# A change to a kernel

A Trainium2 kernel in Tile. Each change is traced through the code before it is run; then its result is given, and at the end why.

## The inputs

From the reference program:

~~~python
kernel_name = 'mk_prb_d2_jaxref_r8_2dc23b'
~~~

The reference program's inputs, by name, type and shape:

~~~text
L0_attn_x: float32 [4, 1024, 128]
L0_attn_Wq: float32 [128, 128]
L0_attn_bq: float32 [128]
L0_attn_Wkv: float32 [16, 128]
L0_attn_bkv: float32 [16]
L0_attn_Wo: float32 [128, 128]
L0_attn_bo: float32 [128]
L0_ffn_q_w: float32 [1024, 128]
L0_ffn_k_w: float32 [1024, 128]
L0_ffn_v_w: float32 [64, 128, 128]
L0_ffn_o_w: float32 [64, 128, 128]
L0_ffn_sel_v_w: float32 [64, 128]
L0_ffn_sel_o_w: float32 [64, 128]
L0_ffn_route_scale: float32 [1]
L1_attn_Wq: float32 [128, 128]
L1_attn_bq: float32 [128]
L1_attn_Wk: float32 [128, 128]
L1_attn_bk: float32 [128]
L1_attn_Wv: float32 [128, 128]
L1_attn_bv: float32 [128]
L1_attn_Wo: float32 [128, 128]
L1_attn_bo: float32 [128]
L1_attn_proj: float32 [16, 64, 8]
L1_ffn_gate_w: float32 [128, 8]
L1_ffn_gate_b: float32 [8]
L1_ffn_w1: float32 [8, 128, 512]
L1_ffn_b1: float32 [8, 512]
L1_ffn_w2: float32 [8, 512, 128]
L1_ffn_b2: float32 [8, 128]
L1_ffn_ws1: float32 [128, 512]
L1_ffn_bs1: float32 [512]
L1_ffn_ws2: float32 [512, 128]
L1_ffn_bs2: float32 [128]
~~~

## The kernel

This version passes the check below. Parts that the changes do not touch are left out, as marked.

~~~python
from contextlib import ExitStack
import concourse.bass as bass
import concourse.tile as tile
from concourse import bass_isa, mybir
from concourse.bass import ds, ts
from concourse.masks import make_identity, make_upper_triangular
from concourse._compat import with_exitstack
F32 = mybir.dt.float32
I32 = mybir.dt.int32
BF16 = mybir.dt.bfloat16
AF = mybir.ActivationFunctionType
ALU = mybir.AluOpType
AX = mybir.AxisListType
PSUM = bass.MemoryType.PSUM
P = 128
B, T, D = 4, 1024, 128
NT = T // P
EPS_LN = 1e-5
NH, HD = 16, 8
NG = NH // 4
NPART = 3
NPAIR = NPART * NPART * HD
NSTACK = NPAIR + NPART
# ... lines 24 to 29 stand in the diff
EPS_FEAT, EPS_DEN = 1e-4, 1e-2
ME, MH = 8, 512
MHC = MH // P
TC = 512
MB = 256
SLOTS = B * T
NBLK = 2 * SLOTS // MB + ME - 1
PER = SLOTS // MB
ROW = D + 2
def bcast(ap, n):
    ap = ap.unsqueeze(len(ap.shape))
    return ap.to_broadcast(list(ap.shape[:-1]) + [n])
@with_exitstack
def two_layers(ctx: ExitStack, tc: tile.TileContext, a: dict, out: bass.AP):
    nc = tc.nc
# ... lines 45 to 51 stand in the diff
    def fixed(shape, name):
        return const.tile(shape, F32, tag=name, name=name)
    x = [fixed([P, NT, D], f"x{b}") for b in range(B)]
    def load_x(b):
        nc.sync.dma_start(x[b], a["x"][b].rearrange("(n p) d -> p n d", p=P))
    load_x(0)
    ident = fixed([P, P], "ident")
    make_identity(nc, ident)
    identb = const.tile([P, P], BF16, tag="identb", name="identb")
    nc.vector.tensor_copy(identb, ident)
    eps_ln = fixed([P, 1], "eps_ln")
    nc.gpsimd.memset(eps_ln, EPS_LN)
    first = fixed([P, SE], "first")
    for e in range(SE):
        nc.gpsimd.memset(first[:, e : e + 1], float(SE - e))
    sel = fixed([P, 2 * SH * SE], "sel")
    nc.sync.dma_start(sel[:, 0 : SH * SE], a["sel_vT"])
    nc.sync.dma_start(sel[:, SH * SE :], a["sel_oT"])
    rs = fixed([P, 1], "rs")
    nc.sync.dma_start(rs, a["route_scale"].unsqueeze(0).to_broadcast([P, 1]))
    wq0 = fixed([P, D], "wq0")
    nc.sync.dma_start(wq0, a["Wq0T"])
    bq0 = fixed([P, 1], "bq0")
# ... lines 75 to 98 left out
    bv0 = fixed([P, HD], "bv0")
    nc.sync.dma_start(bv0, a["bkv0"][HD : 2 * HD].unsqueeze(0).to_broadcast([P, HD]))
    wo0 = fixed([P, D], "wo0")
    nc.sync.dma_start(wo0, a["Wo0T"])
    bo0 = fixed([P, D], "bo0")
    nc.sync.dma_start(bo0, a["bo0"].unsqueeze(0).to_broadcast([P, D]))
    xnT = [fixed([P, T], f"xnT{b}") for b in range(B)]
    gw = fixed([P, ME], "gw")
    gb = fixed([P, ME], "gb")
    NB = ME + 2
    comb = fixed([P, B, NT, NB], "comb")
    nc.gpsimd.memset(comb[:, :, :, ME:NB], 1.0)
    share = fixed([P, 2, B, NT], "share")
    before_me = fixed([P, P], "before_me")
    make_upper_triangular(nc, before_me, 1.0, diag=False)
    all_ones = fixed([P, P], "all_ones")
    nc.gpsimd.memset(all_ones, 1.0)
    begin = fixed([P, ME], "begin")
    nc.vector.tensor_scalar(begin, first, -float(SLOTS), float(SLOTS * SE), ALU.mult, ALU.add)
    filled = fixed([P, ME], "filled")
    nc.vector.tensor_copy(filled, begin)
    hbm = ctx.enter_context(tc.tile_pool(name="hbm", bufs=1, space=bass.MemoryType.DRAM))
    NSLOT = ME * SLOTS + 2 * P
    sorted_x = hbm.tile([NSLOT, ROW], F32, tag="sorted_x", name="sorted_x")
# ... lines 123 to 128 stand in the diff
    nc.gpsimd.iota(number, pattern=[[1, 2]], base=B * T, channel_multiplier=2)
    nc.vector.tensor_scalar(
        nobody[:, :, D].bitcast(I32), number, B * T + P - 1, None, ALU.bitwise_and
    )
    def clear():
        for to, full, n in (
            (sorted_x.rearrange("(n p k) d -> p n (k d)", p=P, k=2),
             nobody.rearrange("p k d -> p (k d)"), NSLOT // (2 * P)),
            (sums[0].rearrange("(n p) d -> p n d", p=P), nobody[:, 0, 0:D], B * NT + 1),
            (sums[1].rearrange("(n p) d -> p n d", p=P), nobody[:, 0, 0:D], B * NT + 1),
        ):
            for k in range(0, n, 8):
                m = min(8, n - k)
                nc.sync.dma_start(
                    to[:, k : k + m], full.unsqueeze(1).to_broadcast([P, m, full.shape[-1]])
                )
# ... lines 145 to 163 stand in the diff
                    xn[:, c, :], x[b][:, n, :], mv[:, n, 0:1], rstd[:, n : n + 1],
                    ALU.subtract, ALU.mult,
                )
            yield
            pt = small(f"lnT{layer}_{b}_{q}")
            for c in range(4):
                nc.tensor.transpose(pt[:, ts(c, P)], xn[:, c, :], ident)
            nc.scalar.copy(xnT[b][:, ts(q, 512)], pt)
            yield
    def top_two(pool, v, groups, low, name, found, ohs=(None, None)):
        def new(n, shape):
            return pool.tile(shape, F32, tag="top_" + n, name=f"{name}_{n}")
        full = [P, groups, SE]
        fb = first.unsqueeze(1).to_broadcast(full)
        for k in range(2):
            m = new(f"m{k}", [P, groups])
            oh = new(f"oh{k}", full) if ohs[k] is None else ohs[k]
            r = new("r", [P, groups])
            nc.vector.tensor_reduce(m, v, axis=AX.X, op=ALU.max)
            nc.vector.tensor_tensor(oh, v, bcast(m, SE), ALU.is_equal)
            nc.vector.tensor_tensor(oh, oh, fb, ALU.mult)
            nc.vector.tensor_reduce(r, oh, axis=AX.X, op=ALU.max)
            nc.vector.tensor_tensor(oh, oh, bcast(r, SE), ALU.is_equal)
            if k == 0:
                nc.vector.scalar_tensor_tensor(v, oh, low, v, ALU.mult, ALU.add)
            found += [m, oh]
            yield
    def weigh(dst, oh0, w0, oh1, w1):
        nc.gpsimd.tensor_tensor(oh0, oh0, bcast(w0, SE), ALU.mult)
        nc.gpsimd.tensor_tensor(oh1, oh1, bcast(w1, SE), ALU.mult)
        nc.gpsimd.tensor_tensor(dst, oh0, oh1, ALU.add)
    def router(b):
# ... lines 196 to 207 left out
        m0, oh0, m1, oh1 = found
        mask = rt.tile([P, NT, ME], F32, tag="mask", name=f"mask{b}")
        nc.vector.tensor_tensor(mask, oh0, oh1, ALU.add)
        yield
        pc = small(f"before{b}")
        for k, m in enumerate((before_me, all_ones)):
            nc.tensor.matmul(
                pc[:, ts(k, NT * ME)], lhsT=m, rhs=mask.rearrange("p n e -> p (n e)"),
                start=True, stop=True,
            )
        pcv = pc[:, 0 : 2 * NT * ME].rearrange("p (k n e) -> p k n e", k=2, n=NT)
        for n in range(NT):
            nc.vector.tensor_tensor(mask[:, n, :], pcv[:, 0, n, :], filled, ALU.add)
            nc.vector.tensor_tensor(filled, pcv[:, 1, n, :], filled, ALU.add)
        slot = rt.tile([P, 2, NT], F32, tag="slot", name=f"slot{b}")
        for k, oh in enumerate((oh0, oh1)):
            to = rt.tile([P, NT, ME], F32, tag="to", name=f"to{b}_{k}")
            nc.vector.tensor_tensor(to, oh, mask, ALU.mult)
            nc.vector.tensor_reduce(slot[:, k, :], to, axis=AX.X, op=ALU.add)
        at_slot = rt.tile([P, 2, NT], I32, tag="at_slot", name=f"at_slot{b}")
        nc.vector.tensor_copy(at_slot, slot)
        ex = rt.tile([P, NT], F32, tag="ex", name=f"ex{b}")
        nc.vector.tensor_tensor(ex, m1, m0, ALU.subtract)
        nc.scalar.activation(ex, ex, AF.Exp)
        nc.vector.tensor_scalar(m0, ex, 1.0, None, ALU.add)
        nc.vector.reciprocal(share[:, 0, b, :], m0)
# ... lines 234 to 240 stand in the diff
                nc.vector.tensor_scalar(
                    xn[:, 0:D], x[b][:, n, :], mv[:, n, 0:1], rstd[:, n : n + 1],
                    ALU.subtract, ALU.mult,
                )
                i = b * NT + n
                nc.gpsimd.tensor_copy(xn[:, D : D + 1].bitcast(I32), token[:, i : i + 1])
                nc.gpsimd.tensor_copy(xn[:, D + 1 : ROW], share[:, k, b, n : n + 1])
                nc.gpsimd.indirect_dma_start(
                    out=sorted_x[:, :],
                    out_offset=bass.IndirectOffsetOnAxis(ap=at_slot[:, k, n : n + 1], axis=0),
                    in_=xn[:, :], in_offset=None,
# ... lines 252 to 254 left out
    with ExitStack() as l0:
        pre = l0.enter_context(tc.tile_pool(name="pre0", bufs=1))
        wst = l0.enter_context(tc.tile_pool(name="wst", bufs=2))
        sw = l0.enter_context(tc.tile_pool(name="sw", bufs=2))
        at = l0.enter_context(tc.tile_pool(name="at", bufs=2))
        dram = l0.enter_context(tc.tile_pool(name="dram", bufs=2, space=bass.MemoryType.DRAM))
        def switch_gates(b):
            pr = sw.tile([P, NT, 2 * SH * SE], F32, tag="ps", name=f"pr{b}")
            for q in range(NT // 4):
                pl = small(f"pl{b}_{q}")
                for c in range(4):
                    nc.tensor.matmul(
                        pl[:, ts(c, P)], lhsT=xnT[b][:, ts(4 * q + c, P)], rhs=sel,
# ... lines 268 to 275 left out
            ng = NT * 2 * SH
            v = pr.rearrange("p n (g e) -> p (n g) e", e=SE)
            found = []
            gates[b] = pre.tile([P, NT, 2 * SH * SE], F32, tag="gates", name=f"gates{b}", bufs=2)
            to = gates[b].rearrange("p n (g e) -> p (n g) e", e=SE)
            oh1 = sw.tile([P, SE, P], F32, tag="gs", name=f"g_oh1{b}", bufs=3)
# ... lines 282 to 287 stand in the diff
            nc.vector.reciprocal(den, den)
            nc.vector.tensor_scalar(den, den, rs, None, ALU.mult)
# ... lines 290 to 299 stand in the diff
            qf = at.tile([P, T], F32, tag="f0", name=f"qf0_{b}", bufs=1)
            for c in range(2):
                ps = small(f"q0ps{b}_{c}")
                nc.tensor.matmul(
                    ps, lhsT=wq0, rhs=xnT[b][:, ts(c, 512)], start=True, stop=True
                )
                nc.vector.tensor_scalar(
                    qf[:, ts(c, 512)], ps, bq0, SCALING, ALU.add, ALU.mult
                )
            yield
            qd = dram.tile([NPART, P, T], BF16, tag="qd0", name=f"qd0_{b}")
# ... lines 311 to 317 stand in the diff
            kf = at.tile([P, T], F32, tag="f0", name=f"kf0_{b}", bufs=1)[0:NSTACK, :]
            ks = at.tile([NSTACK, T], BF16, tag="ks0", name=f"ks0_{b}")
            for c in range(2):
                ps = small(f"k0ps{b}_{c}")
                nc.tensor.matmul(
                    ps[0:NSTACK, :], lhsT=wk0, rhs=xnT[b][:, ts(c, 512)], start=True, stop=True
# ... lines 324 to 329 left out
            for k in range(NPART - 1):
                nc.vector.scalar_tensor_tensor(
                    kf, ks, keep[:, k : k + 1], kf, ALU.mult, ALU.add
# ... lines 333 to 335 left out
            va = at.tile([P, NT, 32], F32, tag="va0", name=f"va0_{b}")
# ... lines 337 to 339 left out
            for n in range(NT):
                nc.tensor.matmul(
                    ps[:, ts(n, HD)], lhsT=xnT[b][:, ts(n, P)], rhs=wv0, start=True, stop=True
# ... lines 343 to 362 left out
        def mqa_maxima(b, g):
# ... lines 364 to 391 left out
            for c in range(2):
                pt = small(f"nmT{b}_{g}_{c}")
# ... lines 394 to 399 left out
                nc.vector.tensor_copy(nmT[:, ts(c, 512)], pt[0 : NPART * 4, :])
            for j in range(NPART):
                nc.sync.dma_start(qs[NPAIR + j : NPAIR + j + 1], nmT[4 * j : 4 * j + 4, :])
        def mqa_values(b, g):
            _, ks, va, ob = state[b]
            qs = queries.pop((b, g))
            yield
            for c in range(2):
                ov = accum(f"ov{b}_{g}_{c}")
                ready = []
                def weigh_values():
                    for kt, pTs in ready:
                        for i, pT in enumerate(pTs):
                            nc.tensor.matmul(
                                ov[32 * i : 32 * i + 32, :], lhsT=va[:, kt, :], rhs=pT,
                                start=(kt == 0), stop=(kt == NT - 1),
                            )
                    ready.clear()
                for kt in range(NT):
                    pTs = []
                    for i in range(4):
                        sc = small(f"sT{b}_{g}_{c}_{kt}_{i}")
                        nc.tensor.matmul(
                            sc, lhsT=ks[:, ts(kt, P)], rhs=qs[:, i, ts(c, 512)],
# ... lines 424 to 430 stand in the diff
                        if i % 2:
                            yield
                    if kt % 2 == 0:
                        weigh_values()
# ... lines 435 to 441 stand in the diff
                for k in range(4):
                    nc.tensor.transpose(pt[:, ts(k, P)], os_[:, ts(k, P)], ident)
                pv = pt.rearrange("p (k i s) -> p k i s", i=4, s=32)
                rc = at.tile([P, 4, 4], F32, tag="rc0", name=f"rc0_{b}_{g}_{c}")
                nc.vector.reciprocal(rc, pv[:, :, :, HD])
                for s in range(2):
                    rows = slice(64 * s, 64 * s + 64)
                    to = ob[:, ts(g, 4), ts(c, 8), :].rearrange("u i (k s) d -> u s k i d", s=2)
                    nc.vector.tensor_tensor(
                        to[:, s], pv[rows, :, :, 0:HD], bcast(rc[rows], HD), ALU.mult
                    )
        def mqa_out(b):
            ob = state.pop(b)[3]
            yield
            aT = at.tile([P, 64, NH], F32, tag="f0", name=f"aT0_{b}", bufs=1)
            for q in range(2):
                pt = small(f"aTp{b}_{q}")
                for k in range(8):
                    nc.tensor.transpose(
                        pt[:, ts(k, 64)], ob[:, 8 * q + k, :, :].rearrange("u h d -> u (h d)"),
                        ident[0:64, 0:64],
                    )
                nc.vector.tensor_copy(
                    aT[:, :, ts(q, 8)].rearrange("c u h -> c h u"),
                    pt.rearrange("c (h u) -> c h u", u=64),
# ... lines 467 to 469 left out
            for q in range(2):
                po = small(f"o0p{b}_{q}")
                for c in range(4):
                    nc.tensor.matmul(
                        po[:, ts(c, P)], lhsT=aTf[:, ts(4 * q + c, P)], rhs=wo0,
                        start=True, stop=True,
                    )
                xs = x[b][:, ts(q, 4), :].rearrange("p n d -> p (n d)")
                nc.vector.tensor_tensor(xs, xs, po, ALU.add)
                yield
# ... lines 480 to 486 stand in the diff
            for r in range(len(groups) + 1):
                sub = []
                if r > 1 and groups[r - 2][1] == NG - 1:
                    sub.append(mqa_out(groups[r - 2][0]))
                if r > 0:
                    sub.append(mqa_values(*groups[r - 1]))
                if r < len(groups):
                    b, g = groups[r]
                    if g == NG - 1 and b + 1 < B:
                        while b + 1 not in rows:
                            yield
                        sub.append(mqa_prepare(b + 1))
                    elif g < NG - 1:
                        mqa_load(b, g + 1)
                    sub.append(mqa_maxima(b, g))
                while sub:
                    for it in list(sub):
                        if next(it, sub) is sub:
                            sub.remove(it)
                    yield
            yield from mqa_out(B - 1)
        gates = {}
        qkm = pre.tile([P, SH, P], F32, tag="qkm", name="qkm")
# ... lines 510 to 525 stand in the diff
            qk = unit.pop((u, "qk"))
# ... lines 527 to 533 stand in the diff
            nc.tensor.matmul(
                pa[:, 0:P], lhsT=qkT[:, 0:P], rhs=qkT[:, P : 2 * P], start=True, stop=True
            )
# ... lines 537 to 543 stand in the diff
                    ps, lhsT=qkm[:, h, :], rhs=xnT[b][:, ts(c, 512)], start=True, stop=True
                )
                nc.scalar.copy(qT[:, ts(c, 512)], ps)
            unit[u, "q"] = qT
        def add_experts(g):
            nc.gpsimd.tensor_tensor(g[:, 0:4, :], g[:, 0:4, :], g[:, 4:8, :], ALU.add)
            nc.gpsimd.tensor_tensor(g[:, 0:2, :], g[:, 0:2, :], g[:, 2:4, :], ALU.add)
        def switch_values(u, n):
            b, h = divmod(u, SH)
            if n == 0:
                unit[u, "v"] = sw.tile([P, NT, P], F32, tag="vs", name=f"vs{u}")
            v = unit[u, "v"]
            g = sw.tile([P, SE, P], F32, tag="gs", name=f"gv{u}_{n}", bufs=3)
# ... lines 557 to 563 stand in the diff
                    g[:, ts(c, 4), :], pv.rearrange("p (e c) -> p e c", e=4),
                    bcast(gates[b][:, n, ds(h * SE + 4 * c, 4)], P), ALU.mult,
# ... lines 566 to 571 stand in the diff
            p = sw.tile([P, T], F32, tag="ps", name=f"ps{u}_{n}")
            for c in range(2):
                sc = small(f"ss{u}_{n}_{c}")
                nc.tensor.matmul(
                    sc, lhsT=qT[:, ts(n, P)], rhs=xnT[b][:, ts(c, 512)], start=True, stop=True
                )
                nc.scalar.copy(p[:, ts(c, 512)], sc)
            nm = sw.tile([P, 1], F32, tag="nms", name=f"nms{u}_{n}")
            nc.vector.tensor_reduce(nm, p, axis=AX.X, op=ALU.max, negate=True)
            sm = sw.tile([P, 1], F32, tag="sms", name=f"sms{u}_{n}", bufs=2 * NT)
            nc.scalar.activation(p, p, AF.Exp, bias=nm, accum_out=sm)
            unit[u, "p", n], unit[u, "sum", n] = p, sm
        def switch_transpose(u, n):
            qg, qt = divmod(n, 4)
            if qt == 0:
                unit[u, "pT", qg] = sw.tile(
                    [P, NT, 512], F32, tag="pTs", name=f"pTs{u}_{qg}", bufs=1
                )
            p, pT = unit.pop((u, "p", n)), unit[u, "pT", qg]
            for k4 in range(2):
                pt = small(f"pTp{u}_{n}_{k4}")
                for k in range(4):
                    nc.tensor.transpose(pt[:, ts(k, P)], p[:, ts(4 * k4 + k, P)], ident)
                dst = pT[:, ts(k4, 4), ts(qt, P)]
                src = pt.rearrange("p (k q) -> p k q", k=4)
                if k4 == 0:
                    nc.vector.tensor_copy(dst, src)
                else:
                    nc.scalar.copy(dst, src)
        def switch_context(u, qg):
            pT, v = unit.pop((u, "pT", qg)), unit[u, "v"]
            cp = accum(f"cp{u}_{qg}")
            for kt in range(NT):
                nc.tensor.matmul(
# ... lines 606 to 612 stand in the diff
            b, h = divmod(u, SH)
            qg, qt = divmod(n, 4)
            cT, sm = unit[u, "c", qg], unit.pop((u, "sum", n))
            nc.vector.reciprocal(sm, sm)
            go = sw.tile([P, SE], F32, tag="go", name=f"go{u}_{n}")
            nc.vector.tensor_scalar(
                go, gates[b][:, n, ds((SH + h) * SE, SE)], sm, None, ALU.mult
            )
            g = sw.tile([P, SE, P], F32, tag="gs", name=f"g_o{u}_{n}", bufs=3)
            for c in range(2):
                po = small(f"po{u}_{n}_{c}")
                nc.tensor.matmul(
                    po, lhsT=cT[:, ts(qt, P)], rhs=unit[u, "w"][1][:, ts(c, 512)],
                    start=True, stop=True,
                )
                nc.vector.tensor_tensor(
                    g[:, ts(c, 4), :], po.rearrange("p (e c) -> p e c", e=4),
                    bcast(go[:, ts(c, 4)], P), ALU.mult,
                )
            add_experts(g)
# ... lines 633 to 653 stand in the diff
        prepared = mqa_prepare(0)
# ... lines 655 to 660 stand in the diff
        aside = None
        for u in range(U + 1):
            b, h = divmod(u, SH)
            for n in range(NT):
                def attend(share):
                    nonlocal credit
                    credit += share * PACE[n]
                    while credit >= 1.0:
# ... lines 669 to 671 left out
                if u == 0 and n < 4:
                    next(gates_0, None)
                    next(gates_0, None)
                    next(prepared, None)
                    next(prepared, None)
                    if n == 3:
                        run(gates_0)
                        run(prepared)
                if u == 0 and n == 0:
                    switch_load(1)
                elif n == 5 and u + 2 < U and u > 0 or u == 0 and n == 7:
                    switch_load(u + 2 if u else 2)
                if u < U:
                    switch_softmax(u, n)
                if u > 0 or n >= 4:
                    attend(0.4)
                if n > 0 and u < U:
                    switch_transpose(u, n - 1)
                elif n == 0 and u > 0:
                    switch_transpose(u - 1, NT - 1)
                if u > 0 and 1 <= n <= 3:
                    switch_output(u - 1, n + 3)
                    if n == 3:
                        switch_output(u - 1, NT - 1)
                elif u < U and n >= 5:
                    switch_output(u, n - 5)
                    if n == 7:
# ... lines 699 to 715 stand in the diff
                    switch_context(u - 1, 1)
                if n == 5 and u + 1 < U:
                    scores = switch_scores(u + 1)
                if n in (5, 6) and u + 1 < U:
                    next(scores, None)
                if n == 7 and u + 1 < U:
                    switch_queries(u + 1)
                if n % 2 == 0 and u > 0:
                    next(cleared, None)
# ... lines 725 to 733 stand in the diff
    nd = ctx.enter_context(tc.tile_pool(name="nd", bufs=2, space=bass.MemoryType.DRAM))
    def late(shape, name):
        return fw.tile(shape, F32, tag=name, name=name)
    w1a, bqk1 = {}, {}
    for n, bn in (("Wk1T", "bk1"), ("Wq1T", "bq1"), ("Wv1T", None)):
        w1a[n] = late([P, D], n)
        nc.sync.dma_start(w1a[n], a[n])
        if bn:
            bqk1[bn] = late([P, 1], bn)
            nc.sync.dma_start(bqk1[bn], a[bn].unsqueeze(1))
# ... lines 744 to 752 left out
    ws1, ws2 = late([P, MH], "ws1"), late([P, MHC, D], "ws2")
    nc.sync.dma_start(ws1, a["ws1"])
    nc.sync.dma_start(ws2, a["ws2"].rearrange("(c p) d -> p c d", p=P))
    bv1 = late([P, D], "bv1")
    nc.sync.dma_start(bv1, a["bv1"].unsqueeze(0).to_broadcast([P, D]))
# ... lines 758 to 768 left out
    own = late([P, 2], "own")
# ... lines 770 to 782 left out
    nc.gpsimd.iota(count, pattern=[[1, NBLK + 1]], base=0, channel_multiplier=0)
# ... lines 784 to 788 left out
    nb = late([P, ME], "nb")
    nc.vector.tensor_tensor(nb, filled, begin, ALU.subtract)
    nc.vector.tensor_scalar(nb, nb, 1.0 / MB, None, ALU.mult)
    more = brief(0, ME, PER, "more")
# ... lines 793 to 795 left out
    nc.vector.tensor_reduce(nb, more, axis=AX.X, op=ALU.add)
    upto = late([P, ME], "upto")
# ... lines 798 to 802 left out
    past = brief(0, NBLK, ME, "past")
# ... lines 804 to 807 left out
    of = late([P, 2, NBLK], "of")
# ... lines 809 to 844 left out
    def features(dT, r, name):
        dd = [small(f"dd{name}_{s}") for s in range(4)]
        for m in range(2):
            for s in range(4):
                rows = slice(32 * s, 32 * s + 32)
# ... lines 850 to 864 left out
    def favor_keys(b):
# ... lines 866 to 870 left out
        for q in range(2):
# ... lines 872 to 877 left out
            pv = ps.rearrange("p (n s c r d) -> p n s c r d", n=4, s=4, c=2, r=2)
# ... lines 879 to 894 left out
        qT, qsq = project(b, "q", "Wq1T", "bq1")
# ... lines 896 to 956 left out
        nc.vector.tensor_reduce(ks, kvT, axis=AX.XY, op=ALU.add)
# ... lines 958 to 960 left out
        pt = small(f"kvt{b}")
# ... lines 962 to 968 left out
    def favor_queries(b):
        qT, dg, kv, ks = favors.pop(b)
# ... lines 971 to 978 left out
        def turn(r):
# ... lines 980 to 982 left out
            for m in range(2):
                for s2 in range(2):
                    pt = small(f"qt{b}_{r}_{m}_{s2}")
# ... lines 986 to 1011 left out
        def normalise(q):
# ... lines 1013 to 1015 left out
            for c in range(2):
                pt = small(f"ot{b}_{q}_{c}")
# ... lines 1018 to 1032 left out
        def turn_back(q):
            pt = small(f"oT1p{b}_{q}")
# ... lines 1035 to 1039 left out
        def add(q):
            pw = small(f"o1w{b}_{q}")
            for n in range(4):
                nc.tensor.matmul(
                    pw[:, ts(n, P)], lhsT=oTT[q][:, n, :], rhs=wo1, start=True, stop=True
                )
            xs = x[b][:, ts(q, 4), :].rearrange("p n d -> p (n d)")
            nc.vector.tensor_tensor(xs, xs, pw, ALU.add)
# ... lines 1048 to 1082 left out
    def shared():
        hTs, accs = {}, {}
        def second(t):
            pc = small(f"cT{t}")
# ... lines 1087 to 1092 left out
            cT = ff.tile([NB, TC], F32, tag="cT", name=f"cTs{t}", bufs=1)
# ... lines 1094 to 1103 left out
        def third(t):
            b, q = divmod(t, T // TC)
            acc = accs.pop(t)
            pt = small(f"yT{t}")
            for n in range(4):
                nc.tensor.transpose(pt[:, ts(n, P)], acc[:, ts(n, P)], ident)
            xs = x[b][:, ts(q, 4), :].rearrange("p n d -> p (n d)")
# ... lines 1111 to 1128 left out
    def experts():
        rows_of = sorted_x.rearrange("(k q p) d -> k p q d", q=MB // P, p=P)
        loaded, seconds, turned, hidden, whose = {}, {}, {}, {}, {}
        def load(j):
            at = nc.sync.value_load(block[0:1, 1, j : j + 1], min_val=0, max_val=ME * PER)
# ... lines 1134 to 1136 left out
            w1 = ff.tile([P, MH], F32, tag="w1", name=f"w1_{j}", bufs=3)
# ... lines 1138 to 1144 left out
        def turn(j):
            pt = small(f"xgT{j}")
# ... lines 1147 to 1152 left out
        def one(j):
            w1, xT = loaded.pop(j)[1], turned.pop(j)
# ... lines 1155 to 1167 left out
        def two(j):
            w2, hT, to = seconds.pop(j), hidden.pop(j), whose.pop(j)
# ... lines 1170 to 1177 left out
            for q in range(MB // P):
# ... lines 1179 to 1181 left out
                nc.gpsimd.indirect_dma_start(
                    out=sums[q][:, :],
                    out_offset=bass.IndirectOffsetOnAxis(
# ... lines 1185 to 1201 left out
    def run(*its):
        its = list(its)
        while its:
            for it in list(its):
                if next(it, its) is its:
                    its.remove(it)
                yield
# ... lines 1209 to 1218 left out
        for _ in run(*its):
# ... lines 1220 to 1223 left out
    for _ in filler:
# ... lines 1225 to 1227 left out
    for k, (b, q) in enumerate(parts):
# ... lines 1229 to 1233 left out
        for m, to in enumerate(sums):
            rows = to[ds(b * T + q * TC, TC), :]
            terms[k, m] = y[:, 2 * (k % 2) + m]
            nc.sync.dma_start(terms[k, m], rows.rearrange("(n p) d -> p n d", p=P))
    for k, (b, q) in enumerate(parts):
        xs = x[b][:, ts(q, 4), :]
# ... lines 1240 to 1297 left out
~~~

## The check

Each version is built for the chip and then run in the instruction-level simulator with its race detector on. The run must end, and the outputs must be finite and agree with the reference within bounds. A version can fail by a data race, a semaphore race, a deadlock, NaN or inf, wrong values, a read of memory that it has not written, or a refusal by the build. The simulator fills memory that was never written with NaN and refuses most reads of bytes that still belong to an earlier tile. Tile gives a tile its slot at its first write; tiles of one tag take their slots in the order in which the code first writes them, while other ready work may be reordered; a deadlock over slots is found when the kernel is built. The race detector takes semaphore waits and drains, with what follows from them, as order. Queue order serves between TensorE's matmuls and transposes, except in the row-tile case below; on another engine it does not order a compute instruction's write after an earlier compute instruction's read, whatever the distance. It also counts as data races, when nothing orders them, two engines on one PSUM bank and 32-partition quadrant, reads included; two matmuls from different row tiles of one tiling mode into one bank and quadrant; and two Pool instructions in which different Q7 cores both read or both write the same 16 partitions, the cores being counted from each operand's start partition. A wait on an engine's compute instruction covers its earlier compute instructions. Most reads of SBUF or PSUM bytes last written under another tensor's name are refused, padding included.

## Change 1, to the kernel above

~~~diff
--- before.py
+++ after.py
@@ -24,6 +24,9 @@
 SCALING = HD ** -0.5
 SH, SE = 8, 8
 SSCALE = P ** -0.5
+NVB = 2 * NT + SE - 1
+VG = 4
+DENSE = 2
 FJ = 64
 FNORM = HD ** -0.25
 FRATIO = FJ ** -0.5
@@ -45,7 +48,9 @@
     const = ctx.enter_context(tc.tile_pool(name="const", bufs=1))
     banks = ctx.enter_context(tc.tile_pool(name="banks", bufs=8, space=PSUM))
     rt = ctx.enter_context(tc.tile_pool(name="rt", bufs=1))
-    ctx.enter_context(tc.manual_schedule(engines={mybir.EngineType.PE}))
+    ctx.enter_context(
+        tc.manual_schedule(engines={mybir.EngineType.PE, mybir.EngineType.SP})
+    )
     def small(name):
         return banks.tile([P, 512], F32, tag="small", name=name)
     accum = small
@@ -123,6 +128,13 @@
     sums = [hbm.tile([B * T + P, D], F32, tag=f"sum{q}", name=f"sum{q}") for q in range(2)]
     token = const.tile([P, B * NT + 1], I32, tag="token", name="token")
     nc.gpsimd.iota(token, pattern=[[P, B * NT + 1]], base=0, channel_multiplier=1)
+    sorted_v = [
+        hbm.tile([NVB * P, D], F32, tag=f"sorted_v{i}", name=f"sorted_v{i}") for i in range(4)
+    ]
+    count_v = const.tile([P, NVB], I32, tag="count_v", name="count_v")
+    nc.gpsimd.iota(count_v, pattern=[[1, NVB]], base=0, channel_multiplier=0)
+    num_v = fixed([P, NVB], "num_v")
+    nc.vector.tensor_copy(num_v, count_v)
     nobody = fixed([P, 2, ROW], "nobody")
     nc.gpsimd.memset(nobody, 0.0)
     number = const.tile([P, 2], I32, tag="number", name="number")
@@ -145,19 +157,20 @@
                 yield
     moments = {}
     def layernorm(layer, b, pool):
-        mv = rt.tile([P, NT, 2], F32, tag="mv", name=f"mv{layer}_{b}")
+        mv = rt.tile([P, NT, 2], F32, tag=f"mv{layer}", name=f"mv{layer}_{b}")
         for n in range(NT):
             st = pool.tile([P, 6], F32, tag="st", name=f"st{layer}_{b}_{n}", bufs=2)
             nc.vector.bn_stats(st, x[b][:, n, :])
             nc.vector.bn_aggr(mv[:, n, :], st)
             if n % 2:
                 yield
-        rstd = rt.tile([P, NT], F32, tag="rstd", name=f"rstd{layer}_{b}")
+        rstd = rt.tile([P, NT], F32, tag=f"rstd{layer}", name=f"rstd{layer}_{b}")
         nc.scalar.activation(rstd, mv[:, :, 1], AF.Sqrt, bias=eps_ln)
         nc.vector.reciprocal(rstd, rstd)
-        moments[b] = mv, rstd
+        moments[layer, b] = mv, rstd
         for q in range(NT // 4):
-            xn = pool.tile([P, 4, D], F32, tag="xn", name=f"xn{layer}_{b}_{q}")
+            xn = pool.tile([P, 512], F32, tag="cTs", name=f"xn{layer}_{b}_{q}", bufs=3)
+            xn = xn.rearrange("p (n d) -> p n d", d=D)
             for c in range(4):
                 n = 4 * q + c
                 nc.vector.tensor_scalar(
@@ -234,7 +247,7 @@
         nc.vector.tensor_tensor(share[:, 1, b, :], ex, share[:, 0, b, :], ALU.mult)
         weigh(comb[:, b, :, 0:ME], oh0, share[:, 0, b, :], oh1, share[:, 1, b, :])
         yield
-        mv, rstd = moments[b]
+        mv, rstd = moments[1, b]
         for n in range(NT):
             for k in range(2):
                 xn = rt.tile([P, ROW], F32, tag="xslot", name=f"xslot{b}_{n}_{k}", bufs=2)
@@ -282,6 +295,11 @@
             ohs = to, oh1.rearrange("p n (g e) -> p (n g) e", e=SE)
             yield from top_two(pre, v, ng, -4.0, f"g{b}", found, ohs)
             m0, oh0, m1, oh1 = found
+            if b == 0:
+                yield from rows_of_values(0)
+            slots = pre.tile([P, ng], F32, tag="top_r", name=f"slots{b}")
+            slots = slots.rearrange("p (k n h) -> p k n h", k=2, n=NT)
+            yield from places(b, gates[b], oh1.rearrange("p (n g) e -> p n (g e)", n=NT), slots)
             den = pre.tile([P, ng], F32, tag="den", name=f"den{b}")
             nc.vector.tensor_tensor(den, m0, m1, ALU.add)
             nc.vector.tensor_scalar(den, den, 1e-9, None, ALU.max)
@@ -290,10 +308,86 @@
             nc.vector.tensor_tensor(m0, m0, den, ALU.mult)
             nc.vector.tensor_tensor(m1, m1, den, ALU.mult)
             yield
-            weigh(to, oh0, m0, oh1, m1)
+            own = slice(0 if b == 0 else SH, 2 * SH)
+            oh0, oh1 = (
+                oh.rearrange("p (n g) e -> p n g e", n=NT)[:, :, own, :] for oh in (oh0, oh1)
+            )
+            w0, w1 = (m.rearrange("p (n g) -> p n g", n=NT) for m in (m0, m1))
+            weigh(oh0, oh0, w0[:, :, own], oh1, w1[:, :, own])
+            free = gates[b][:, :, DENSE * SE : SH * SE]
+            for k, w in enumerate((w0, w1)):
+                nc.vector.tensor_copy(free[:, :, ts(k, SH)].bitcast(I32), slots[:, k])
+                nc.gpsimd.tensor_copy(free[:, :, ts(2 + k, SH)], w[:, :, 0:SH])
+            yield
+            if b > 0:
+                while b not in turn_of:
+                    yield
+                yield from rows_of_values(b)
             nc.gpsimd.tensor_tensor(
                 x[b], x[b], bo0.unsqueeze(1).to_broadcast([P, NT, D]), ALU.add
             )
+            yield
+        turn_of = set()
+        def rows_of_values(b):
+            xv = row_of[b] = sw.tile([P, NT, D], F32, tag="xv", name=f"xv{b}", bufs=1)
+            mv, rstd = moments[0, b]
+            for n in range(NT):
+                nc.vector.tensor_scalar(
+                    xv[:, n, :], x[b][:, n, :], mv[:, n, 0:1], rstd[:, n : n + 1],
+                    ALU.subtract, ALU.mult,
+                )
+                if n % 4 == 3:
+                    yield
+        def places(b, oh0, oh1, slots):
+            nv = SH * SE
+            to = sw.tile([P, SE, P], F32, tag="gs", name=f"places{b}", bufs=3)
+            to = to.rearrange("p e d -> p (e d)")
+            mask, pos = to[:, 0 : NT * nv], to[:, NT * nv : 2 * NT * nv]
+            mask_n = mask.rearrange("p (n k) -> p n k", n=NT)
+            pos_n = pos.rearrange("p (n k) -> p n k", n=NT)
+            nc.vector.tensor_tensor(mask_n, oh0[:, :, 0:nv], oh1[:, :, 0:nv], ALU.add)
+            yield
+            pcs = []
+            for k, m in enumerate((before_me, all_ones)):
+                pc = small(f"places{b}_{k}")
+                nc.tensor.matmul(pc, lhsT=m, rhs=mask, start=True, stop=True)
+                pcs.append(pc.rearrange("p (n k) -> p n k", n=NT))
+            sofar = pre.tile([P, nv], F32, tag="sofar", name=f"sofar{b}")
+            for n in range(NT):
+                if n == 0:
+                    nc.vector.tensor_copy(pos_n[:, n, :], pcs[0][:, n, :])
+                    nc.vector.tensor_copy(sofar, pcs[1][:, n, :])
+                else:
+                    nc.vector.tensor_tensor(pos_n[:, n, :], pcs[0][:, n, :], sofar, ALU.add)
+                    nc.vector.tensor_tensor(sofar, pcs[1][:, n, :], sofar, ALU.add)
+            yield
+            more = mask.rearrange("p (k c) -> p k c", c=NT)
+            nc.vector.scalar_tensor_tensor(
+                more, bcast(sofar, NT), float(SLOTS // P),
+                begin.unsqueeze(1).to_broadcast([P, nv, NT]), ALU.mult, ALU.is_gt,
+            )
+            nb = pre.tile([P, nv], F32, tag="nbv", name=f"nbv{b}")
+            nc.vector.tensor_reduce(nb, more, axis=AX.X, op=ALU.add)
+            upto = pre.tile([P, SH, SE], F32, tag="uptov", name=f"uptov{b}", bufs=2)
+            upto_of[b] = upto
+            nbh = nb.rearrange("p (h e) -> p h e", e=SE)
+            nc.vector.tensor_copy(upto, nbh)
+            for e in range(1, SE):
+                nc.vector.tensor_tensor(
+                    upto[:, :, e], upto[:, :, e], upto[:, :, e - 1], ALU.add
+                )
+            nc.vector.tensor_tensor(nbh, upto, nbh, ALU.subtract)
+            for_all = nb.unsqueeze(1).to_broadcast([P, NT, nv])
+            nc.vector.scalar_tensor_tensor(
+                pos_n, for_all, float(P), pos_n, ALU.mult, ALU.add
+            )
+            yield
+            for k, oh in enumerate((oh0, oh1)):
+                nc.vector.tensor_tensor(mask_n, oh[:, :, 0:nv], pos_n, ALU.mult)
+                nc.vector.tensor_reduce(
+                    slots[:, k], mask_n.rearrange("p n (h e) -> p n h e", e=SE),
+                    axis=AX.X, op=ALU.add,
+                )
             yield
         state, queries = {}, {}
         def mqa_prepare(b):
@@ -311,7 +405,7 @@
             for i in range(NPART):
                 if i > 0:
                     nc.vector.tensor_tensor(qf, qf, qp, ALU.subtract)
-                qp = at.tile([P, T], BF16, tag="qp0", name=f"qp0_{b}_{i}")
+                qp = at.tile([P, T], BF16, tag="qp0", name=f"qp0_{b}_{i}", bufs=1)
                 nc.gpsimd.tensor_copy(qp, qf)
                 nc.sync.dma_start(qd[i], qp)
                 yield
@@ -424,7 +518,7 @@
                             start=True, stop=True,
                         )
                         pT = at.tile(
-                            [P, 512], F32, tag="pT0", name=f"pT0_{b}_{g}_{c}_{kt}_{i}", bufs=12
+                            [P, 512], F32, tag="pT0", name=f"pT0_{b}_{g}_{c}_{kt}_{i}", bufs=10
                         )
                         nc.scalar.activation(pT, sc, AF.Exp)
                         pTs.append(pT)
@@ -435,7 +529,7 @@
                     ready.append((kt, pTs))
                 yield
                 weigh_values()
-                os_ = at.tile([P, 512], F32, tag="os0", name=f"os0_{b}_{g}_{c}", bufs=1)
+                os_ = at.tile([P, 512], F32, tag="pT0", name=f"os0_{b}_{g}_{c}", bufs=10)
                 nc.vector.tensor_copy(os_, ov)
                 yield
                 pt = small(f"oT{b}_{g}_{c}")
@@ -480,7 +574,7 @@
             if b == 0:
                 nc.sync.dma_start(gw, a["gate_w"])
                 nc.sync.dma_start(gb, a["gate_b"].unsqueeze(0).to_broadcast([P, ME]))
-            yield from layernorm(1, b, pre)
+            yield from layernorm(1, b, sw)
             yield from router(b)
         def first_attention():
             groups = [(b, g) for b in range(B) for g in range(NG)]
@@ -510,16 +604,20 @@
         unit = {}
         def switch_load(u):
             b, h = divmod(u, SH)
-            vw = wst.tile([P, SE, P], F32, tag="vw", name=f"vw{u}")
             ow = wst.tile([P, SE, P], F32, tag="ow", name=f"ow{u}")
             if b == 0:
                 qk = wst.tile([P, 2, P], F32, tag="qk", name=f"qk{u}")
                 nc.sync.dma_start(qk[:, 0, :], a["q_wT"][:, ts(h, P)])
                 nc.sync.dma_start(qk[:, 1, :], a["k_wT"][:, ts(h, P)])
                 unit[u, "qk"] = qk
-            nc.sync.dma_start(vw, a["v_w"][ts(h, SE)].rearrange("e d p -> d e p"))
+            vws = []
+            for c in range(2 if u < DENSE else 0):
+                vws.append(wst.tile([P, VG, P], F32, tag="vb", name=f"vw{u}_{c}", bufs=3))
+                nc.sync.dma_start(
+                    vws[c], a["v_w"][ds(h * SE + 4 * c, 4)].rearrange("e d p -> d e p")
+                )
             nc.sync.dma_start(ow, a["o_w"][ts(h, SE)].rearrange("e p d -> p e d"))
-            unit[u, "w"] = vw.rearrange("d e p -> d (e p)"), ow.rearrange("p e d -> p (e d)")
+            unit[u, "w"] = vws, ow.rearrange("p e d -> p (e d)")
         def switch_scores(u):
             if (u, "qk") not in unit:
                 return
@@ -527,7 +625,7 @@
             pt = small(f"qkT{u}")
             for j in range(2):
                 nc.tensor.transpose(pt[:, ts(j, P)], qk[:, j, :], ident)
-            qkT = sw.tile([P, 512], F32, tag="cTs", name=f"qkT{u}")
+            qkT = sw.tile([P, 512], F32, tag="cTs", name=f"qkT{u}", bufs=3)
             nc.vector.tensor_copy(qkT[:, 0 : 2 * P], pt[:, 0 : 2 * P])
             yield
             pa = small(f"qkp{u}")
@@ -537,7 +635,7 @@
             nc.vector.tensor_scalar(qkm[:, u, :], pa[:, 0:P], SSCALE, None, ALU.mult)
         def switch_queries(u):
             b, h = divmod(u, SH)
-            qT = sw.tile([P, T], F32, tag="qTs", name=f"qTs{u}")
+            qT = sw.tile([P, T], F32, tag="qTs", name=f"qTs{u}", bufs=1)
             for c in range(2):
                 ps = small(f"qks{u}_{c}")
                 nc.tensor.matmul(
@@ -557,7 +655,7 @@
             for c in range(2):
                 pv = small(f"pv{u}_{n}_{c}")
                 nc.tensor.matmul(
-                    pv, lhsT=xnT[b][:, ts(n, P)], rhs=unit[u, "w"][0][:, ts(c, 512)],
+                    pv, lhsT=xnT[b][:, ts(n, P)], rhs=unit[u, "w"][0][c].rearrange("d e p -> d (e p)"),
                     start=True, stop=True,
                 )
                 nc.vector.tensor_tensor(
@@ -566,6 +664,89 @@
                 )
             add_experts(g)
             nc.gpsimd.tensor_tensor(v[:, n, :], g[:, 0, :], g[:, 1, :], ALU.add)
+        row_of, upto_of = {}, {}
+        def plan(u):
+            b, h = divmod(u, SH)
+            past = pre.tile([P, NVB, SE], F32, tag="pastv", name=f"pastv{u}")
+            nc.vector.tensor_tensor(
+                past, bcast(num_v, SE),
+                upto_of[b][:, h, :].unsqueeze(1).to_broadcast([P, NVB, SE]), ALU.is_ge,
+            )
+            of = pre.tile([P, NVB], F32, tag="ofv", name=f"ofv{u}")
+            nc.vector.tensor_reduce(of, past, axis=AX.X, op=ALU.add)
+            nc.vector.tensor_scalar(
+                of, of, float(SE - 1), float(h * SE), ALU.min, ALU.add
+            )
+            block_v = pre.tile([P, NVB], I32, tag="blockv", name=f"blockv{u}", bufs=2)
+            nc.vector.tensor_copy(block_v, of)
+            unit[u, "of"] = block_v
+            unit[u, "sorted"] = sorted_v[u % 4]
+            unit[u, "y"] = dram.tile([NVB * P, P], F32, tag="yv", name=f"yv{u}")
+        def column(u, k, n):
+            b, h = divmod(u, SH)
+            i = DENSE * SE + SH * k + h
+            return gates[b][:, n, i : i + 1]
+        def scatter(u, i):
+            n, k = divmod(i, 2)
+            nc.gpsimd.indirect_dma_start(
+                out=sorted_v[u % 4][:, :],
+                out_offset=bass.IndirectOffsetOnAxis(ap=column(u, k, n).bitcast(I32), axis=0),
+                in_=row_of[u // SH][:, n, :], in_offset=None,
+            )
+        def group_load(u, g):
+            m = min(VG, NVB - VG * g)
+            if g == 0:
+                plan(u)
+            xs = sw.tile([P, VG, D], F32, tag="xs", name=f"xs{u}_{g}", bufs=3)
+            rows = unit[u, "sorted"][ds(VG * P * g, m * P), :]
+            nc.sync.dma_start(xs[:, 0:m, :], rows.rearrange("(k p) d -> p k d", p=P))
+            wb = wst.tile([P, VG, P], F32, tag="vb", name=f"vb{u}_{g}", bufs=3)
+            for i in range(m):
+                j = VG * g + i
+                e = nc.sync.value_load(
+                    unit[u, "of"][0:1, j : j + 1], min_val=0, max_val=SH * SE - 1
+                )
+                nc.sync.dma_start(
+                    wb[:, i : i + 1, :], a["v_w"][ds(e, 1)].rearrange("e d p -> d e p")
+                )
+            unit[u, "g", g] = xs, wb, m
+        def group_turn(u, g):
+            xs, _, m = unit[u, "g", g]
+            pt = small(f"xvT{u}_{g}")
+            for i in range(m):
+                nc.tensor.transpose(pt[:, ts(i, P)], xs[:, i, :], ident)
+            xT = sw.tile([P, 512], F32, tag="cTs", name=f"xvT{u}_{g}", bufs=3)
+            nc.scalar.copy(xT[:, 0 : m * P], pt[:, 0 : m * P])
+            unit[u, "T", g] = xT
+        def group_product(u, g):
+            xs, wb, m = unit.pop((u, "g", g))
+            xT = unit.pop((u, "T", g))
+            pv = small(f"pg{u}_{g}")
+            for i in range(m):
+                nc.tensor.matmul(
+                    pv[:, ts(i, P)], lhsT=xT[:, ts(i, P)], rhs=wb[:, i, :],
+                    start=True, stop=True,
+                )
+            nc.scalar.copy(xs[:, 0:m, :].rearrange("p k d -> p (k d)"), pv[:, 0 : m * P])
+            rows = unit[u, "y"][ds(VG * P * g, m * P), :]
+            nc.sync.dma_start(rows.rearrange("(k p) d -> p k d", p=P), xs[:, 0:m, :])
+        def gather(u, n):
+            if n == 0:
+                unit[u, "v"] = sw.tile([P, NT, P], F32, tag="vs", name=f"vs{u}")
+            v = unit[u, "v"][:, n, :]
+            for k in range(2):
+                y = sw.tile([P, P], F32, tag="yg", name=f"yg{u}_{n}_{k}", bufs=3)
+                nc.gpsimd.indirect_dma_start(
+                    out=y[:, :], out_offset=None, in_=unit[u, "y"][:, :],
+                    in_offset=bass.IndirectOffsetOnAxis(
+                        ap=column(u, k, n).bitcast(I32), axis=0
+                    ),
+                )
+                w = column(u, 2 + k, n)
+                if k == 0:
+                    nc.vector.tensor_scalar(v, y, w, None, ALU.mult)
+                else:
+                    nc.vector.scalar_tensor_tensor(v, y, w, v, ALU.mult, ALU.add)
         def switch_softmax(u, n):
             b, h = divmod(u, SH)
             qT = unit[u, "q"]
@@ -606,7 +787,7 @@
                     cp, lhsT=v[:, kt, :], rhs=pT[:, kt, :],
                     start=(kt == 0), stop=(kt == NT - 1),
                 )
-            cT = sw.tile([P, 512], F32, tag="cTs", name=f"cTs{u}_{qg}")
+            cT = sw.tile([P, 512], F32, tag="cTs", name=f"cTs{u}_{qg}", bufs=3)
             nc.scalar.copy(cT, cp)
             unit[u, "c", qg] = cT
         def switch_output(u, n):
@@ -633,21 +814,25 @@
             nc.gpsimd.tensor_tensor(g[:, 0, :], g[:, 0, :], g[:, 1, :], ALU.add)
             nc.gpsimd.tensor_tensor(x[b][:, n, :], x[b][:, n, :], g[:, 0, :], ALU.add)
         U = SH * B
-        weights = (3.2, 2.2, 2.2, 1.8, 3.2, 2.2, 2.2, 1.8)
+        weights = (3.0, 2.4, 2.4, 2.1, 2.9, 2.4, 2.4, 2.1)
         steps0 = (NG * B + 1) * 38
         PACE = [w * steps0 / ((U - 0.5) * sum(weights)) for w in weights]
         LATER = {5: (4,), 6: (5,), 7: (6, 7)}
-        VALUES = {1: (0,), 2: (1,), 3: (2, 3), **LATER}
+        PAIR = (
+            (1, 1, 1, 1, 1, 1, 2, 2, 2, 1, 1, 1, 1, 0, 0, 0),
+            (1, 1, 1, 1, 1, 1, 0, 0, 0, 1, 1, 1, 1, 2, 2, 2),
+        )
         def run(it):
             for _ in it:
                 pass
         def row_ahead(b):
-            yield from layernorm(0, b, pre)
+            yield from layernorm(0, b, sw)
             rows.add(b)
             yield from switch_gates(b)
         rows = set()
+        empty = nobody[:, 0, 0:D]
         switch_load(0)
-        run(layernorm(0, 0, pre))
+        run(layernorm(0, 0, sw))
         gates_0 = switch_gates(0)
         run(switch_scores(0))
         switch_queries(0)
@@ -655,6 +840,11 @@
         next(prepared)
         for b in range(1, B):
             load_x(b)
+        for i in (2, 3, 0, 1):
+            nc.sync.dma_start(
+                sorted_v[i].rearrange("(k p) d -> p k d", p=P),
+                empty.unsqueeze(1).to_broadcast([P, NVB, D]),
+            )
         steps = first_attention()
         cleared = clear()
         credit = 0.0
@@ -699,17 +889,51 @@
                         switch_output(u, 3)
                 if u > 0 or n >= 4:
                     attend(0.3)
+                if h == 2 and n == 0 and b + 1 < B:
+                    aside = row_ahead(b + 1)
                 if h == SH - 3 and n == 0 and b + 1 < B:
-                    aside = row_ahead(b + 1)
+                    turn_of.add(b + 1)
                 if aside is not None and next(aside, aside) is aside:
                     aside = None
                 if u == 0:
                     if n == 3:
                         for i in range(NT):
                             switch_values(0, i)
-                if u + 1 < U:
-                    for i in ({4: range(4), **LATER} if u == 0 else VALUES).get(n, ()):
-                        switch_values(u + 1, i)
+                    for i in {4: range(4), **LATER}.get(n, ()):
+                        switch_values(1, i)
+                if u == 0 and 4 <= n:
+                    for i in range(4 * (n - 4), 4 * (n - 3)):
+                        scatter(2, i)
+                if u == 1:
+                    for i in range(3 * n, min(3 * n + 3, 2 * NT)):
+                        scatter(3, i)
+                odd = u % 2
+                v = u + 3 if odd else u + 2
+                if u > 0 and v < U:
+                    for k, counts in enumerate(PAIR):
+                        done = sum(counts[: n + 8 * (1 - odd)])
+                        for i in range(done, done + counts[n + 8 * (1 - odd)]):
+                            scatter(v + k, i)
+                NG_V = -(-NVB // VG)
+                v = u + 1
+                if DENSE <= v < U:
+                    if n == 0 and v == DENSE:
+                        group_load(v, 0)
+                        group_load(v, 1)
+                    if 1 <= n <= NG_V:
+                        group_product(v, n - 1)
+                    if n < NG_V:
+                        group_turn(v, n)
+                    if n + 2 < NG_V:
+                        group_load(v, n + 2)
+                    if n == 7:
+                        gather(v, 0)
+                        gather(v, 1)
+                if DENSE <= v + 1 < U and u > 0 and n >= 6:
+                    group_load(v + 1, n - 6)
+                if DENSE <= u < U and n < 3:
+                    gather(u, 2 * n + 2)
+                    gather(u, 2 * n + 3)
                 if n == 4 and u < U:
                     switch_context(u, 0)
                 elif n == 0 and u > 0:
@@ -725,9 +949,6 @@
                 if u > 0 or n >= 4:
                     attend(0.3)
         run(steps)
-    ctx.enter_context(
-        tc.manual_schedule(engines={mybir.EngineType.PE, mybir.EngineType.SP})
-    )
     fw = ctx.enter_context(tc.tile_pool(name="fw", bufs=1))
     fa = ctx.enter_context(tc.tile_pool(name="fa", bufs=1))
     ff = ctx.enter_context(tc.tile_pool(name="ff", bufs=2))
~~~

### Trace

1. The diff, hunk by hunk.
 - Constants: NVB = 2*8+8-1 = 23, VG = 4, DENSE = 2.
 - Scheduling: `manual_schedule` over PE becomes one over PE and SP, now for layer 0 too; the later second call goes.
 - DRAM `sorted_v` x4 of [2944,128], const `count_v` and `num_v`.
 - `layernorm`: tags `mv0/mv1`, `rstd0/rstd1`; `xn` moves to tag `cTs`, bufs 3.
 - `switch_gates`: adds `rows_of_values` (tag `xv`, one buffer) and `places` (tag `gs`, two PSUM banks, `sofar`, `nbv`, `uptov`). Slots and weights go into unused gate columns.
 - `qp0` bufs 1, `pT0` bufs 10 with `os_` sharing it, `qTs` bufs 1.
 - `switch_load`: `vb` tiles (bufs 3) for units 0 and 1 only; `ow` unchanged in `wst` (bufs 2).
 - New `plan`, `scatter`, `group_load/turn/product` and `gather`; tags `xs`, `vb`, `cTs`, `yg`, `yv`.
 - Main loop: `row_ahead` at h=2, `turn_of` at h=5, new pacing of scatters, groups and gathers; four fills of `sorted_v`.

2. Slot arithmetic. `begin` is SLOTS*(SE-first) = 4096*e, so `sofar*32 > 4096*c` is sofar > 128c, for c = 0..7. `nb` is then ceil(count/128), at most 8. With 2048 assignments over 8 experts the sum of ceilings is at most 23 = NVB. `upto - nb` gives the first block, times P plus the position. The largest slot is below 2944, and `plan` counts experts with `upto <= j`, clipped to 7. The numbers agree.

3. Gate columns. `free` covers columns 16..63. Slots take 16..31 and weights 32..47; `column` reads 16+8k+h for k = 0..3. The dense units 0 and 1 of batch 0 read columns 0..15, and outputs read 64..127. No overlap arises, and the int bits are written through `.bitcast(I32)` and read the same way.

4. Is `weigh` right with `dst` equal to `oh0`? The two products are made first and the add writes elementwise in place. `places` read the one-hots earlier, and Tile tracks the write after those reads. This closes.

5. Scatter counts. PAIR row 0 sums to 6+6+4 = 16, row 1 to 6+0+4+6 = 16. Units 4 and 5 are scattered at u=1 and u=2. Unit 4 is complete at u=2, n=4 and loaded at n=6; unit 5 is complete at u=2, n=7 and loaded at u=3, n=6. Units 8 and 9 begin at u=5, n=0, the trip that adds `turn_of` and advances `aside` through `rows_of_values` rows 0..3 before `scatter`. Row 0 therefore exists. Stale rows in `sorted_v` are finite (zero fill, or rows of an earlier unit) and never gathered.

6. Tag `gs`, 3 slots: `oh1` and `places` are held together for some steps, leaving one for `g_o`. Slots come from a free pool, so the third can be reused. This does not block.

7. Does the SP queue, now in trace order, ever wait on PE work that itself needs a later SP DMA? First place: `switch_load(1)` at u=0, n=0. `vw0_0`, `vw0_1`, `vw1_0` fill `vb`; `vw1_1` must wait for `switch_values(0, 7)` at n=3. The three calls of `next(prepared)` traced before it already issue `qd[0]` and `qd[1]`, so `qp0` and then `f0` can still turn over. The printed PE work up to n=3 needs xnT, weights and banks only. This one passes on the printed lines.

8. Second place: tag `ow`, `ow = wst.tile([P, SE, P], F32, tag="ow", name=f"ow{u}")`, with `wst` having `bufs=2`. `ow0` and `ow1` hold both slots. `switch_load(2)` is called at u=0, n=7, by `u == 0 and n == 7`. Its `nc.sync.dma_start(ow, ...)` is the first write of `ow2`, so it needs `ow0` released.

9. When is `ow0` last read? It is the rhs of `po` in `switch_output(0, n)`. At u=0 the calls are n=5,6,7 with rows 0,1,2, then `switch_output(u, 3)`. At u=1 come `switch_output(u - 1, n + 3)` for n=1,2,3 (rows 4,5,6) and row 7 at n=3. So `ow2` can be loaded only after PE has run the matmuls of u=1, n=3.

10. What stands behind `ow2` on SP? At u=1, n=0, `group_load(v, 0)` with v=2 issues the SP DMA into `xs2_0`, its value loads and the `wb` loads, all later in trace order than `ow2`. In the same trip `group_turn(v, n)` is traced, whose `nc.tensor.transpose(pt[:, ts(i, P)], xs[:, i, :], ident)` reads `xs2_0`. On PE, also in trace order, this precedes `switch_output(0, 4)` of n=1 and the later rows.

11. The cycle: SP stops at `ow2` until PE finishes `switch_output(0, 7)`; PE stops at `group_turn(2, 0)` until SP loads `xs2_0`; that load is behind `ow2`. Could either engine pass the blocked instruction? Both are named in `engines={mybir.EngineType.PE, mybir.EngineType.SP}`, so neither is reordered. The Trainium skill's account of TensorE says MATMULs start and complete in program order; only LDWEIGHTS is pulled ahead, so the later output matmuls cannot overtake the transpose. Before the change, SP was free in layer 0 and no such transpose existed.

12. Is it an accident of the first units? At u=1, n=5, `switch_load(3)` needs `ow1`, last read by `switch_output(1, 7)` at u=2, n=3. `group_load(3, 0)` follows on SP at u=1, n=6, and `group_turn(3, 0)` stands on PE at u=2, n=0. The same cycle recurs in every middle unit.

13. Space, briefly. Smaller: `pT0` 4 KiB, `os0` 2, `qp0` 2, `qTs` 4, weights 2, `xn` 2. Larger: `xs` 6, `xv` 4, `cTs` 2, `yg` 1.5, plus small plan tiles. Growth is near zero.

14. Weighing: layout, indices and scatter order hold. The `ow` cycle needs no particular timing, being fixed by trace order on two engines and two slots. The expected outcome is a deadlock, most likely found at build when `ow2` cannot get a slot.

Verdict before the run: it deadlocks (chance of passing: 6 in 100).

### Result

The version deadlocked.

~~~text
DeadlockException: Deadlock detected!
Tile va0_2_15591 (needed by I-15592, InstMemset from kernel.py::431) is waiting for a slot of tag 'va0' of pool 'at' (bufs=2); all of that tag's slots are held by va0_0_440, va0_1_6952.
Tile xv1_5526 (needed by I-5527, InstTensorScalarPtr from kernel.py::335) is waiting for a slot of tag 'xv' of pool 'sw' (bufs=1); all of that tag's slots are held by xv0_379.
Tile blockv4_2910 (needed by I-2911, InstTensorCopy from kernel.py::681) is waiting for a slot of tag 'blockv' of pool 'pre0' (bufs=2); all of that tag's slots are held by blockv2_1037, blockv3_1799.
Tile ofv5_4107 (needed by I-4108, InstTensorReduce from kernel.py::676) is waiting for a slot of tag 'ofv' of pool 'pre0' (bufs=1); all of that tag's slots are held by ofv4_2907.
Tile pastv6_5246 (needed by I-5247, InstTensorTensor from kernel.py::671) is waiting for a slot of tag 'pastv' of pool 'pre0' (bufs=1); all of that tag's slots are held by pastv5_4105.
Tile ow2_875 (needed by I-879, InstDMACopy from kernel.py::619) is waiting for a slot of tag 'ow' of pool 'wst' (bufs=2); all of that tag's slots are held by ow0_191, ow1_306.
Tile go0_6_1474 (needed by I-1475, InstTensorScalarPtr from kernel.py::799) is waiting for a slot of tag 'go' of pool 'sw' (bufs=2); all of that tag's slots are held by go0_4_1225, go0_5_1346.
If the tiles on a line above must be live at the same time, raise bufs= for their tag or give some of them another tag.
  line 1515, in kernel: with tile.TileContext(nc) as tc:
~~~

## Trying a fix

Steps 8 to 12 found this. The message's ow2 waits in wst (bufs=2) for ow0 and ow1; go0_6 waits behind the stalled PE. A repair must trace each ow load after switch_output(u - 1, 7), at n=3; moving the call needs no third buffer.

~~~diff
--- before.py
+++ after.py
@@ -870,6 +870,6 @@
                 if u == 0 and n == 0:
                     switch_load(1)
-                elif n == 5 and u + 2 < U and u > 0 or u == 0 and n == 7:
-                    switch_load(u + 2 if u else 2)
+                elif n == 4 and u > 0 and u + 1 < U:
+                    switch_load(u + 1)
                 if u < U:
                     switch_softmax(u, n)
~~~

At n=4 of unit u, ow of u+1 takes the slot of u-1, whose last matmul stands at n=3. Its first use is at n=5 of u+1, and qk is in place before switch_scores at n=5. Every unit is loaded once and no space is added. The main risk is a second SP cycle hidden until now, likely in mqa_load, whose slots stand on left-out lines; tag cTs is also tight. Chance of passing: 58 in 100.

The patched version passed the check.

The run confirms that the patch cures the fault for the check, with two `ow` slots and both engines still scheduled; it was not run on a chip. "A repair must trace each ow load after" is too wide: `ow1` stays at u=0, n=0. It gives up lead: `qk` is now loaded one trip before `switch_scores` and could go earlier. The risk in `mqa_load` was a guess; no second cycle showed.

## Why change 1 failed

The deciding rule is that a load into a rotating tag waits for the last reader of the slot it takes. On two engines held to the code's order, that reader must not stand behind work that needs a later load. The order comes from `manual_schedule`, the slot count from `bufs=2`. Before the change SP was free in layer 0, so later loads could pass a waiting `ow` load, and PE had no `group_turn` that needed one.

On a chip. The build stops while the instructions are being ordered, so no program exists and nothing reaches a chip.

The trace in hindsight. The forecast of the trace was right, and steps 8 to 11 decided it. The recounts hold: 23 blocks, both rows of PAIR summing to 16, and the last reads of `ow0` and `ow1`. The pass of the patched version bears out the conclusion of step 7, since `switch_load(1)` kept its place. Its list of what PE needs up to n=3 is too short: `switch_transpose` also reads `p`, and the matmuls in `places` read `mask`. Other engines compute both, and no printed line makes either wait for a later SP load. Step 11 rested on reading `manual_schedule` as fixed order, which no printed line defines; both results agree with it. The recurrence in step 12 was not run alone: the first build stopped at `ow2`, and the patch moved the later loads too.

To carry over. When a change fixes a second engine's order (here SP beside PE), find for each load into a rotating tag the last reader of the slot that it takes, and check that neither that reader nor an instruction ahead of it on its engine needs a load standing behind this one.
